# A change to a kernel

A Trainium2 kernel in raw Bass. Each change is traced through the code before it is run; then its result is given, and at the end why.

## The inputs

From the reference program:

~~~python
kernel_name = 'mk_vit_tower_cls_d2_tok_img1024_r4_85823e'
~~~

The reference program's inputs, by name, type and shape:

~~~text
x: float32 [8, 256, 64, 2]
cls_tok: float32 [1, 1, 256]
L0_tok_log_dt: float32 [256]
L0_tok_inv_A_real: float32 [256, 64]
L0_tok_A_imag: float32 [256, 64]
L0_tok_B_ri: float32 [256, 64, 2]
L0_attn_W_qkv: float32 [256, 768]
L0_attn_b_qkv: float32 [768]
L0_attn_W_proj: float32 [256, 256]
L0_attn_b_proj: float32 [256]
L0_ffn_Wr: float32 [256, 8]
L0_ffn_W1: float32 [8, 256, 384]
L0_ffn_W2: float32 [8, 384, 256]
L0_ffn_W3: float32 [8, 256, 384]
L1_attn_in_proj_w: float32 [768, 256]
L1_attn_in_proj_b: float32 [768]
L1_attn_out_proj_w: float32 [256, 256]
L1_attn_out_proj_b: float32 [256]
L1_attn_Qp_w: float32 [64, 256]
L1_attn_Qp_b: float32 [64]
L1_attn_Kp_w: float32 [64, 256]
L1_attn_Kp_b: float32 [64]
L1_attn_Vp_w: float32 [256, 256]
L1_attn_Vp_b: float32 [256]
L1_attn_lam: float32 []
L1_attn_ff1_w: float32 [1024, 256]
L1_attn_ff1_b: float32 [1024]
L1_attn_ff2_w: float32 [256, 1024]
L1_attn_ff2_b: float32 [256]
L1_attn_ln1_g: float32 [256]
L1_attn_ln1_b: float32 [256]
L1_attn_ln2_g: float32 [256]
L1_attn_ln2_b: float32 [256]
L1_ffn_w_gate: float32 [704, 256]
L1_ffn_w_up: float32 [704, 256]
L1_ffn_w_down: float32 [256, 704]
~~~

## The kernel

This version passes the check below. Parts that the changes do not touch are left out, as marked.

~~~python
import math
from contextlib import ExitStack
import concourse.bass as bass
from concourse import mybir
ALU = mybir.AluOpType
ACT = mybir.ActivationFunctionType
AX = mybir.AxisListType
F32 = mybir.dt.float32
I32 = mybir.dt.int32
U32 = mybir.dt.uint32
ds = bass.ds
P = 128
BATCH = 8
HID = 256
SEQ = 256
NST = 64
TOK = HID + 1
KC = SEQ // P
TILES = BATCH * 2 + 1
CLS = TILES - 1
LN_EPS = 1e-5
class Steps:
    def __init__(self, eng, sem, per_unit=0):
        self.eng, self.sem, self.per = eng, sem, per_unit
        self.base, self.before, self.n = 0, 0, 0
    def begin(self):
        self.before, self.n = self.base + self.n, 0
    def unit(self, u):
        self.base, self.n = self.before + u * self.per, 0
# ... lines 30 to 32 left out
        self.base, self.n = self.before + units * self.per, 0
    def __call__(self, ins):
        ins.then_inc(self.sem, 1)
        self.n += 1
        return self.base + self.n
    def wait(self):
        self.eng.wait_ge(self.sem, self.base + self.n)
# ... lines 40 to 47 left out
def clear_spent(pool, mem):
    for handle in mem["spent"]:
        pool.sem_clear(handle)
def bc(ap, axis, count):
    ap = ap.unsqueeze(axis)
    shape = list(ap.shape)
    shape[axis] = count
    return ap.broadcast_to(shape)
# ... lines 56 to 58 left out
def accurate_exp(nc, s, x, n, p):
    ts, stt = nc.vector.tensor_scalar, nc.vector.scalar_tensor_tensor
# ... lines 61 to 64 left out
    s(ts(p, n, ROUND_BIASED, None, ALU.subtract))
    s.wait()
    s(stt(x, p, -LN2_HIGH, x, ALU.mult, ALU.add))
    s.wait()
    s(stt(x, p, -LN2_LOW, x, ALU.mult, ALU.add))
    s.wait()
    s(ts(p, x, 1.0 / math.factorial(7), None, ALU.mult))
    s(ts(n.bitcast(I32), n.bitcast(I32), 23, None, ALU.logical_shift_left))
    s.wait()
    for k in range(6, 0, -1):
        s(stt(p, p, 1.0 / math.factorial(k), x, ALU.add, ALU.mult))
        s.wait()
    s(stt(x, p, 1.0, n, ALU.add, ALU.mult))
    s.wait()
def tokenizer(nc, mem, io, loads, sem, sb, pb):
# ... lines 80 to 85 left out
    x_ri, b_ri, inva, aimag, logdt, cls_tok, ident_in, x_rows = io
    h, ident = mem["h"], mem["ident"]
    zero = sb("tk_zero", [P, SEQ])
# ... lines 89 to 103 left out
    ps = pb("tk_ps", [P, 8, 512])
# ... lines 105 to 108 left out
    (loaded, x_in, vst, pst, chain, g_re, g_im, g_sb, g_ps, w16, powers16, powers_v, powers_p, powers_a, u_re, u_im,
     u_act, q_block, k_ps, k_sb, t_ps, t_sb, begun, cls_in, fetched, eye, emptied) = (sem("tk_" + n) for n in (
        "loaded", "x_in", "vst", "pst", "chain", "g_re", "g_im", "g_sb", "g_ps", "w16", "powers16", "powers_v",
        "powers_p", "powers_a", "u_re", "u_im", "u_act", "q_block", "k_ps", "k_sb", "t_ps", "t_sb", "begun", "cls_in",
        "fetched", "eye", "emptied"))
    def grid(t, j):
        return t[:, 0:t.shape[1] // j * j].rearrange("p (h j) -> p h j", j=j)
    def block_out(p, r, lo, n):
        return U[:, p, r, lo:lo + n].rearrange("p h (c a) -> p h c a", c=BATCH)[:, :, :, 1:NA]
    def temporary(t, n):
        return t[:, 0:n * BATCH * (NA - 1)].rearrange("p (h c a) -> p h c a", h=n, c=BATCH)
    def placed(c):
        return (h[:, 2 * c:2 * c + 2, :].rearrange("p q (a b) -> p q a b", b=NB),
                ps[:, c, :].rearrange("p (a q b) -> p q a b", a=NA, q=2))
    with nc.Block() as block:
        @block.sync
        def _(sp):
            sp.dma_start(decay, inva).then_inc(loaded, 16)
            for q in range(2):
                sp.dma_start(E[q * NST:(q + 1) * NST, 0, 1, :],
                             logdt[q * P:(q + 1) * P].partition_broadcast(NST)).then_inc(loaded, 16)
            sp.dma_start(frequency[:, :], aimag).then_inc(loaded, 16)
            sp.dma_start(B2[:, :, :], b_ri.rearrange("r p h -> p r h")).then_inc(x_in, 16)
            sp.dma_start(C[:, :, :, :], x_ri.rearrange("r p c h -> p r c h")).then_inc(x_in, 16)
            sp.dma_start(ident[:, :], ident_in).then_inc(x_in, 16)
            sp.wait_ge(pst, 1)
            sp.dma_start(h[0:BATCH, CLS, :], cls_tok[0, 0, :].partition_broadcast(BATCH)).then_inc(cls_in, 16)
# ... lines 136 to 145 stand in the diff
            act.wait_ge(g_im, 1)
            cp(GP[:, 1], G[:, 1], ACT.Copy).then_inc(g_ps, 1)
            act.wait_ge(g_re, 1)
            cp(G[:, 0], GP[:, 0], ACT.Copy).then_inc(g_sb, 1)
            act.wait_ge(g_sb, 1)
            def first_step(k, p):
                cp(U[:, p].rearrange("p r h (c a) -> p r h c a", c=BATCH)[:, :, :, :, 0],
                   G[:, :, :, ds(k * HB, HB)].rearrange("p q c h -> p q h c"), ACT.Copy).then_inc(u_act, 1)
            def block_powers(k, p):
                cp(QB[:, p, :, :, :], Q[:, :, ds(k * HB, HB), :], ACT.Copy).then_inc(q_block, 1)
            def take(k, p):
                act.wait_ge(k_ps, k + 1)
                cp(KT[:, :, ds(k * HB // 2, HB // 2)].rearrange("p n i -> p i n"),
# ... lines 159 to 172 left out
            for g in range(1, 8, 2):
                act.wait_ge(t_ps, g + 1)
                cp(*placed(g), ACT.Copy).then_inc(t_sb, 1)
        @block.gpsimd
        def _(pool):
            clear_spent(pool, mem)
            s = Steps(pool, pst)
            tt, ts = nc.gpsimd.tensor_tensor, nc.gpsimd.tensor_scalar
            s(nc.gpsimd.memset(h[:, CLS, :], 0.0))
            s(nc.gpsimd.memset(zero[:, :], 0.0))
            nc.gpsimd.memset(mem["eye8"][:, :, :], 0.0).then_inc(eye, 1)
            pool.wait_ge(eye, 1)
            nc.gpsimd.affine_select(out=mem["eye8"][:, :, :], in_=mem["eye8"][:, :, :], compare_op=ALU.not_equal,
                                    fill=1.0, base=0, pattern=[[1, BATCH], [-1, BATCH]], channel_multiplier=0
                                    ).then_inc(eye, 1)
            pool.wait_ge(chain, 1)
            pool.wait_ge(x_in, 3 * 16)
            cr, ci = C[:, 0], C[:, 1]
            br, bi = bc(B2[:, 0], 1, BATCH), bc(B2[:, 1], 1, BATCH)
# ... lines 192 to 205 left out
            s(tt(PA[:, 0, :, 1], a, b, ALU.subtract))
# ... lines 207 to 211 left out
            for m, j in ((1, 1), (2, 2), (4, 3)):
# ... lines 213 to 215 left out
                for q, (u, v, op) in enumerate(((wr, wi, ALU.subtract), (wi, wr, ALU.add))):
# ... lines 217 to 234 left out
            s.begin()
            s.per = 3
            def block_im(k, p, first):
# ... lines 238 to 241 left out
                g = G[:, :, :, ds(k * HB + HV, n)].rearrange("p q c h -> p q h c")
                pa = PA[:, :, ds(k * HB + HV, n), 1:NA]
                a, b = (temporary(TI[:, q], n) for q in range(2))
                s(tt(a, bc(g[:, 1], 3, NA - 1), bc(pa[:, 0], 2, BATCH), ALU.mult))
# ... lines 246 to 257 left out
        def _(dve):
            s = Steps(dve, vst)
            tt, ts, stt = nc.vector.tensor_tensor, nc.vector.tensor_scalar, nc.vector.scalar_tensor_tensor
# ... lines 261 to 312 left out
            dve.wait_ge(x_in, 3 * 16)
# ... lines 314 to 327 left out
            dve.wait_ge(g_ps, 1)
# ... lines 329 to 351 left out
            for g in range(0, 8, 2):
                dve.wait_ge(t_ps, g + 1)
                nc.vector.tensor_copy(*placed(g)).then_inc(t_sb, 1)
            dve.wait_ge(t_sb, BATCH)
        @block.tensor
        def _(pe):
            def products(k, p, first):
# ... lines 359 to 366 left out
                for i in range(HB // 2):
                    for r in range(2):
                        for j in range(2):
                            for q in range(2):
                                rows = slice(q * NST, (q + 1) * NST)
# ... lines 372 to 382 left out
            pe.wait_ge(x_in, 3 * 16)
# ... lines 384 to 391 left out
def aggregate(nc, mem, tiles=range(TILES)):
    for t in tiles:
        nc.vector.bn_aggr(mem["mv"][:, t, :], mem["bn"][:, t, :])
def reciprocal_deviation(nc, pool, mem, s, ranges=(slice(0, TILES),)):
# ... lines 396 to 403 left out
def shift(nc, pool, mem, s, ranges=(slice(0, TILES),)):
# ... lines 405 to 417 left out
def normalise(nc, mem, t, out):
    h, mv, rstd = mem["h"], mem["mv"], mem["rstd"]
    if isinstance(t, int):
        src, m, r = h[:, t, :], mv[:, t, 0:1], rstd[:, t:t + 1]
    else:
        src, m, r = h[:, ds(t, 1), :], mv[:, ds(t, 1), 0], rstd[:, ds(t, 1)]
    return nc.vector.tensor_scalar(out, src, m, r, ALU.subtract, ALU.mult)
# ... lines 425 to 427 left out
    ts = nc.vector.tensor_scalar
# ... lines 429 to 433 left out
def banded_scores(nc, s, S, T):
    tt, stt = nc.vector.tensor_tensor, nc.vector.scalar_tensor_tensor
# ... lines 436 to 442 left out
def banded_attention(nc, mem, w, loads, sem, sb, pb):
    h, ident = mem["h"], mem["ident"]
    SCALE = 0.25
    xn = sb("ba_xn", [P, 2, SEQ])
# ... lines 447 to 454 left out
    S = sb("ba_s", [P, 2, 2, TOK])
# ... lines 456 to 461 left out
    on = sb("ba_on", [P, 2, SEQ])
# ... lines 463 to 467 left out
    ps = pb("ba_ps", [P, 8, 512])
# ... lines 469 to 476 left out
    with nc.Block() as block:
        @block.sync
        def _(sp):
# ... lines 480 to 483 left out
        def _(pool):
# ... lines 485 to 490 left out
            def front(u, p):
                if not isinstance(u, int):
                    pool.wait_ge(z["k_ps"], u - 1)
                nc.gpsimd.tensor_copy(xT[:, p, :, 0:1], xTc[:, :, ds(u, 1)]).then_inc(z["xc_ready"], 1)
# ... lines 495 to 516 left out
        def _(act):
# ... lines 518 to 520 left out
            def queries(u, p):
                act.wait_ge(z["x_ps"], u + 1)
                nc.scalar.activation(xT[:, p, :, 1:TOK], ps[:, XB, :].rearrange("p (k t) -> p k t", k=KC),
                                     ACT.Copy).then_inc(z["xt_ready"], 1)
# ... lines 525 to 579 left out
        def _(dve):
            s = Steps(dve, z["vst"], 16)
            tt, ts, stt = nc.vector.tensor_tensor, nc.vector.tensor_scalar, nc.vector.scalar_tensor_tensor
# ... lines 583 to 592 left out
            normalise(nc, mem, CLS, xnc[:, :]).then_inc(z["xn_ready"], 1)
            def front(u):
# ... lines 595 to 597 left out
                normalise(nc, mem, 2 * u + 1, xn[:, 1, :]).then_inc(z["xn_ready"], 1)
            def values(u):
# ... lines 600 to 603 left out
                tt(vc[:, ds(u, 1), :], ps[:, CB, 0:SEQ], w["bv"][:, :], ALU.add).then_inc(z["v_sb"], 1)
# ... lines 605 to 674 left out
        def _(pe):
            pe.wait_ge(z["xn_ready"], 1)
# ... lines 677 to 680 left out
            def turn(u):
                pe.wait_ge(z["xn_ready"], u + 2)
# ... lines 683 to 692 left out
            def queries(u, p):
                pe.wait_ge(z["xt_ready"], u + 1)
# ... lines 695 to 715 left out
            def weighted(u, v_taken):
                pe.wait_ge(z["v_sb"], v_taken)
                pe.wait_ge(z["pt_sb"], u + 1)
                for t in range(2):
                    for c in range(2):
                        last = nc.tensor.matmul(ps[:, VB, t * SEQ:(t + 1) * SEQ], pt[:, c, t * P:(t + 1) * P],
                                                v[:, u, c, :] if isinstance(u, int) else v[:, ds(u, 1), c, :],
# ... lines 723 to 739 left out
            def body(u, p, first, more):
                pe.wait_ge(z["qk_sb"], 4 * u + 4)
                for t in range(2):
                    for k in range(KC):
                        rhs = kT[:, u, k, :] if isinstance(u, int) else kT[:, ds(u, 1), k, :]
# ... lines 745 to 781 left out
            for c in range(3):
                n, lo = (P, 1 + c * P) if c < 2 else (1, 0)
                last = nc.tensor.transpose(ps[0:n, KB, c * BATCH:(c + 1) * BATCH], E[0:BATCH, 0, 0, lo:lo + n],
# ... lines 785 to 801 left out
HIGH = 0xFFFFF000 - (1 << 32)
F32R = mybir.dt.float32r
def high_part(eng, out, src):
    return eng.tensor_scalar(out.bitcast(I32), src.bitcast(I32), HIGH, None, ALU.bitwise_and)
def split_product(nc, out, lhs, rhs, start, stop):
    for i, (a, b) in enumerate(((0, 0), (0, 1), (1, 0))):
        last = nc.tensor.matmul(out, lhs[a], rhs[b], start=start and i == 0,
                                stop=stop and i == 2)
    return last
NE, HD = 8, 384
# ... lines 812 to 817 stand in the diff
    T1 = TILES + 1
    xn = sb("ex_xn", [P, TILES, SEQ])
    xs = sb("ex_xs", [P, 2, KC, 2 * P])
    lg = sb("ex_lg", [P, TILES, NE + 6])
    top = sb("ex_top", [P, TILES, 8])
    rep = sb("ex_rep", [P, TILES, 8])
    lr = sb("ex_lr", [P, TILES, NE + 6])
    wt = sb("ex_wt", [P, TILES, NE])
    tot = sb("ex_tot", [P, TILES])
    valid = sb("ex_valid", [P, TILES])
    sel = sb("ex_sel", [P, TILES, NE])
    before = sb("ex_before", [P, P])
    ones = sb("ex_ones", [P, P])
    cnt = sb("ex_cnt", [P, NE])
# ... lines 832 to 837 stand in the diff
    owner_i = sb("ex_owner_i", [P, NT], I32)
    place = sb("ex_place", [P, TILES, NE])
    hit = sb("ex_hit", [P, TILES, NE])
    pos = sb("ex_pos", [P, 2, TILES])
    pos_i, share = mem["pos_i"], mem["share"]
    xin = sb("ex_xin", [P, XBUFS, SEQ])
    xT = sb("ex_xT", [P, 2, KC, P])
    sl = sb("ex_sl", [P, 2, HD])
    hid = sb("ex_hid", [P, 2, HD])
    hT = sb("ex_hT", [P, 2, NJ, P])
# ... lines 848 to 858 stand in the diff
    y_out = [sem("ex_y_out%d" % b) for b in range(3)]
    def rows_of(t):
        return BATCH if t == CLS else P
    with nc.Block() as block:
        @block.sync
# ... lines 864 to 881 stand in the diff
        @block.gpsimd
        def _(pool):
            s = Steps(pool, z["pst"])
            reciprocal_deviation(nc, pool, mem, s, (slice(0, 2),))
# ... lines 886 to 892 stand in the diff
            s(g.memset(valid[:, :], 1.0))
            s.wait()
            s(g.affine_select(out=before[:, :], in_=before[:, :], compare_op=ALU.is_ge, fill=0.0, base=-1,
                              pattern=[[1, P]], channel_multiplier=-1))
# ... lines 897 to 907 stand in the diff
                                         in_=xn[0:n, t, :], in_offset=None).then_inc(z["scattered"], 16)
        @block.scalar
        def _(act):
            cp = nc.scalar.activation
            for u in range(BATCH + 1):
                act.wait_ge(z["x_ps"], u + 1)
                if u >= 2:
                    act.wait_ge(z["lg_ps"], u - 1)
                cols = BATCH if u == BATCH else 2 * P
                cp(xs[:, u % 2, :, 0:cols], ps[:, XB + u % 2, :].rearrange("p (k t) -> p k t", k=KC)[:, :, 0:cols],
                   ACT.Copy).then_inc(z["xs_ready"], 1)
            act.wait_ge(z["d_ready"], 1)
            cp(wt[:, :, :], wt[:, :, :], ACT.Exp).then_inc(z["ex_ready"], 1)
            def turned(t):
                act.wait_ge(z["xt_ps"], t + 1)
                if t >= 2:
                    act.wait_ge(z["u_ps"], t - 1)
                cp(xT[:, t % 2], ps[:, XB + t % 2, 0:2 * P].rearrange("p (k t) -> p k t", k=KC), ACT.Copy
                   ).then_inc(z["xt_ready"], 1)
            def result(t):
                act.wait_ge(z["y_ps"], t + 1)
                if t >= 3:
                    act.wait_ge(y_out[t % 3], 16 * (t // 3))
                cp(y[:, t % 3, :], ps[:, YB, 0:SEQ], ACT.Copy).then_inc(z["y_ready"], 1)
            turned(0)
            for t in range(NT):
                act.wait_ge(z["g_ps"], t + 1)
# ... lines 935 to 937 left out
                if t + 1 < NT:
                    turned(t + 1)
                if t >= 1:
                    result(t - 1)
            result(NT - 1)
        @block.vector
        def _(dve):
            tt, ts, stt = nc.vector.tensor_tensor, nc.vector.tensor_scalar, nc.vector.scalar_tensor_tensor
            s = Steps(dve, z["vst"])
# ... lines 947 to 978 stand in the diff
            s(nc.vector.tensor_reduce(tot[:, :], wt[:, :, :], AX.X, ALU.add))
            s.wait()
# ... lines 981 to 1016 stand in the diff
                s(tt(hit[:, :, :], hit[:, :, :], wt[:, :, :], ALU.mult))
                s.wait()
                s(nc.vector.tensor_reduce(share[:, a, :], hit[:, :, :], AX.X, ALU.add))
                s.wait()
            def hidden(t):
                dve.wait_ge(z["u_ps"], t + 1)
                dve.wait_ge(z["sl_ready"], t + 1)
                if t >= 2:
                    dve.wait_ge(z["ht_ps"], t - 1)
# ... lines 1026 to 1032 left out
            for t in range(NT):
# ... lines 1034 to 1036 left out
            turned(NT - 1)
            s.wait()
        @block.tensor
        def _(pe):
            mm = nc.tensor.matmul
            def turn(u):
                pe.wait_ge(z["xn_ready"], u + 1)
                if u >= 2:
                    pe.wait_ge(z["xs_ready"], u - 1)
                rows, tiles = (BATCH, 1) if u == BATCH else (P, 2)
                for t in range(tiles):
                    for k in range(KC):
                        last = nc.tensor.transpose(ps[:, XB + u % 2, k * 2 * P + t * P:k * 2 * P + t * P + rows],
                                                   xn[0:rows, 2 * u + t, k * P:(k + 1) * P],
                                                   ident[0:rows, 0:rows])
# ... lines 1052 to 1075 stand in the diff
                if t >= 2:
                    pe.wait_ge(z["xt_ready"], t - 1)
                for k in range(KC):
                    last = nc.tensor.transpose(ps[:, XB + t % 2, k * P:(k + 1) * P],
                                               xin[:, t % XBUFS, k * P:(k + 1) * P], ident[:, :])
                last.then_inc(z["xt_ps"], 1)
            def up(t, m, e):
                bank, done = ((GB, "g_ps"), (UB, "u_ps"))[m]
                for k in range(KC):
                    last = mm(ps[:, bank + t % 2, 0:HD], xT[:, t % 2, k, :],
                              raw[:, ds(e, 1), m, k * HD:(k + 1) * HD], start=(k == 0), stop=(k == KC - 1))
# ... lines 1087 to 1095 left out
            def down(t, e):
# ... lines 1097 to 1099 left out
                for j in range(NJ):
                    last = mm(ps[:, YB, 0:SEQ], hT[:, t % 2, j, :], raw[:, ds(e, 1), 2, j * SEQ:(j + 1) * SEQ],
                              start=(j == 0), stop=(j == NJ - 1))
                last.then_inc(z["y_ps"], 1)
            owners = [None] * NT
            turn_rows(0)
            for t in range(NT):
                owners[t] = nc.tensor.value_load(owner_i[0:1, t:t + 1], min_val=0, max_val=NE - 1)
                if t + 1 < NT:
                    turn_rows(t + 1)
                pe.wait_ge(z["xt_ready"], t + 1)
# ... lines 1111 to 1118 left out
            turn_hidden(NT - 1)
            down(NT - 1, owners[NT - 1])
def fused_attention(nc, mem, w, d, loads, sem, sb, pb):
    ident, zt, h = mem["ident"], mem["z"], mem["h"]
    pos_i, share, y_rows = mem["pos_i"], mem["share"], d["y_rows"]
    NH, DH, R, KEEP, FILL = 16, 16, 64, 51, 5
# ... lines 1125 to 1134 left out
    xn = sb("fa_xn", [P, 2, SEQ])
# ... lines 1136 to 1174 left out
    top = sb("fa_top", [P, 8])
    rep = sb("fa_rep", [P, 8])
# ... lines 1177 to 1189 left out
    at = sb("fa_at", [P, 2, 2], U32)
# ... lines 1191 to 1193 left out
    ps = pb("fa_ps", [P, 8, 512])
# ... lines 1195 to 1212 left out
    def bank(j):
# ... lines 1214 to 1227 left out
    with nc.Block() as block:
        @block.sync
        def _(sp):
# ... lines 1231 to 1350 left out
        def _(pool):
# ... lines 1352 to 1356 left out
            def gather(out, index, done):
                g.indirect_dma_start(out=out, out_offset=None, in_=y_rows[:, :],
                                     in_offset=bass.IndirectOffsetOnAxis(ap=index, axis=0)).then_inc(z[done], 16)
            def routed_rows(u):
                if not isinstance(u, int) or u:
                    pool.wait_ge(z["mixed"], u + 1)
                g.tensor_copy(at[:, :, :], pos_i[:, :, ds(2 * u, 2)]).then_inc(z["at_ready"], 1)
# ... lines 1364 to 1368 left out
            def deviations(u):
                ps_.unit(u)
                pool.wait_ge(z["mixed"], u + 2)
                if not isinstance(u, int) or u:
                    pool.wait_ge(z["xn_ready"], u)
# ... lines 1374 to 1381 left out
                g.tensor_scalar(dev[:, 1], dev[:, 1], -1.0, None, ALU.mult).then_inc(z["norm_ready"], 1)
# ... lines 1383 to 1406 left out
            def base(u):
                pool.wait_ge(z["xn_ready"], u + 1)
                g.tensor_tensor(zt[:, ds(2 * u, 2), :], xn[:, :, :], bc(sbo[:, :], 1, 2), ALU.add
                                ).then_inc(z["zb_ready"], 1)
            def low_parts(u, p):
                pool.wait_ge(z["qh_ready"], u + 1)
                g.tensor_tensor(qhl[:, 1], qf[:, p], qhl[:, 0], ALU.subtract).then_inc(z["ql_ready"], 1)
                pool.wait_ge(z["kh_ready"], u + 1)
                g.tensor_tensor(khl[:, 1], kf[:, :, :], khl[:, 0], ALU.subtract).then_inc(z["kl_ready"], 1)
# ... lines 1416 to 1425 left out
            def class_values(u, p):
# ... lines 1427 to 1429 left out
                g.tensor_tensor(vblk[:, p, :, 0:DH], vcb[:, p, :].rearrange("k (h d) -> k h d", h=NH),
                                bc(ident[0:NH, 0:NH], 2, DH), ALU.mult).then_inc(z["vblk_ready"], 1)
            def shared_context(u, p):
# ... lines 1433 to 1436 left out
                g.tensor_copy(ccT[:, :, ds(u, 1)], cx[:, p, :, SEQ:TOK]).then_inc(z["cc_ready"], 1)
# ... lines 1438 to 1482 left out
        def _(act):
# ... lines 1484 to 1486 left out
            normalised(nc, mem, h, CLS, xnc[:, :]).then_inc(z["xnc_ready"], 1)
            def rows(u):
# ... lines 1489 to 1491 left out
                act.wait_ge(z["norm_ready"], u + 1)
# ... lines 1493 to 1495 left out
                last.then_inc(z["xn_ready"], 1)
# ... lines 1497 to 1656 left out
        def _(dve):
            tt, ts, stt = nc.vector.tensor_tensor, nc.vector.tensor_scalar, nc.vector.scalar_tensor_tensor
# ... lines 1659 to 1670 left out
            def mix_class():
                rows = slice(0, BATCH)
# ... lines 1673 to 1678 left out
                nc.vector.bn_aggr(mem["mv"][:, CLS, :], mem["bn"][:, CLS, :]).then_inc(z["mixed"], 1)
            def mix(u, part):
# ... lines 1681 to 1683 left out
                elif part == 2:
                    if not isinstance(u, int) or u:
                        dve.wait_ge(z["norm_ready"], u)
# ... lines 1687 to 1715 left out
            dve.sem_inc(z["const_ready"], 1)
# ... lines 1717 to 1759 left out
            def keep_round(s, r, src, dst, tp, rp):
# ... lines 1761 to 1768 left out
                s(nc.vector.match_replace(out=dst, in_to_replace=tp, in_values=src if r == 0 else dst,
                                          imm_value=-2.0))
# ... lines 1771 to 1901 left out
        def _(pe):
            mm = nc.tensor.matmul
            def turn_rows(u):
                pe.wait_ge(z["xn_ready"], u + 1)
# ... lines 1906 to 1912 left out
            def projected(u, j, name):
# ... lines 1914 to 1916 left out
                for c in range(KC):
                    lo = (KC * j + c) * P
# ... lines 1919 to 1943 left out
            def class_query(u):
# ... lines 1945 to 1948 left out
                mm(ps[0:1, SB + 1, 0:TOK], q2[:, 0:1], k2[:, :], start=True, stop=True).then_inc(z["cq_ps"], 1)
            def head_scores(u, p, j):
                if j == 0:
# ... lines 1952 to 1954 left out
                    if isinstance(u, int) and u == 0:
                        pe.wait_ge(z["const_ready"], 1)
# ... lines 1957 to 2161 left out
def feed_forward(nc, mem, w, weights, own, loads, sem, sb, pb):
# ... lines 2163 to 2178 left out
    ps = pb("ff_ps", [P, 8, 512])
# ... lines 2180 to 2191 left out
    with nc.Block() as block:
        @block.sync
        def _(sp):
# ... lines 2195 to 2204 left out
        def _(pool):
            s = Steps(pool, z["pst"])
            for some in (slice(0, 2), slice(2, TILES)):
                reciprocal_deviation(nc, pool, mem, s, (some,))
                shift(nc, pool, mem, s, (some,))
                pool.sem_inc(z["norm_ready"], 1)
# ... lines 2211 to 2214 left out
            def with_bias(u, p):
                pool.wait_ge(z["xn_ready"], u + 1)
# ... lines 2217 to 2255 left out
        def _(act):
            def centred(u, p):
# ... lines 2258 to 2260 left out
                normalised(nc, mem, zt, u, x[:, p, :]).then_inc(z["xn_ready"], 1)
            def turned(u, p):
# ... lines 2263 to 2266 left out
                last.then_inc(z["xt_ready"], 1)
# ... lines 2268 to 2279 left out
            act.wait_ge(z["norm_ready"], 1)
            centred(0, 0)
            centred(1, 1)
            act.wait_ge(z["norm_ready"], 2)
# ... lines 2284 to 2289 left out
        def _(dve):
            s = Steps(dve, z["vst"])
            tt, stt = nc.vector.tensor_tensor, nc.vector.scalar_tensor_tensor
# ... lines 2293 to 2337 left out
        def _(pe):
            mm = nc.tensor.matmul
            def turn(u, p):
                pe.wait_ge(z["xn_ready"], u + 1)
                if not isinstance(u, int) or u >= 2:
                    pe.wait_ge(z["xt_ready"], u - 1)
# ... lines 2344 to 2347 left out
            def hidden(u, p):
                pe.wait_ge(z["xt_ready"], u + 1)
# ... lines 2350 to 2379 left out
    ts, tt = nc.vector.tensor_scalar, nc.vector.tensor_tensor
    s(nc.vector.tensor_reduce(sc, src, AX.X, ALU.max, apply_absolute_value=True))
# ... lines 2382 to 2402 left out
def quantised_ffn(nc, mem, w, out, sem, sb, pb):
# ... lines 2404 to 2424 left out
    ps = pb("qf_ps", [P, 8, 512])
    DB, GB, TB, YB = 0, 1, 5, 7
# ... lines 2427 to 2434 left out
    def tiles(eng, body):
# ... lines 2436 to 2450 left out
    def turned_weights(j):
        bank = ps[:, 1 + j % 7, :]
# ... lines 2453 to 2461 left out
    with nc.Block() as block:
        @block.sync
        def _(sp):
            with sp.Fori(0, BATCH) as b:
                sp.wait_ge(z["h_done"], 2 * b + 2)
                sp.dma_start(out[ds(b, 1), 1:TOK, :].rearrange("b (c p) l -> p (b c) l", p=P),
                             h[:, ds(2 * b, 2), :]).then_inc(z["stored"], 16)
            sp.wait_ge(z["h_done"], TILES)
            sp.dma_start(out[:, 0, :], h[0:BATCH, CLS, :]).then_inc(z["stored"], 16)
            sp.wait_ge(z["stored"], 16 * (BATCH + 1))
        @block.gpsimd
        def _(pool):
            s = Steps(pool, z["pst"])
            for some in (slice(0, 2), slice(2, TILES)):
                reciprocal_deviation(nc, pool, mem, s, (some,))
                shift(nc, pool, mem, s, (some,))
                pool.sem_inc(z["norm_ready"], 1)
            clear_spent(pool, mem)
            def rows(u, p):
# ... lines 2481 to 2499 left out
        def _(act):
            cp = nc.scalar.activation
            def centred(u, p):
                if started(u, 2):
                    act.wait_ge(z["xg_ready"], u - 1)
                normalised(nc, mem, h, u, x[:, p, :]).then_inc(z["xn_ready"], 1)
            act.wait_ge(z["norm_ready"], 1)
            centred(0, 0)
            centred(1, 1)
            act.wait_ge(z["norm_ready"], 2)
# ... lines 2510 to 2515 left out
            def rows(u):
# ... lines 2517 to 2519 left out
                cp(xT[:, :, :], ps[:, TB + 1, XC:XC + 2 * P].rearrange("p (k t) -> p k t", k=KC), ACT.Copy
                   ).then_inc(z["xt_ready"], 1)
# ... lines 2522 to 2548 left out
        def _(dve):
# ... lines 2550 to 2570 left out
            def rows(u, p):
                dve.wait_ge(z["xn_ready"], u + 1)
# ... lines 2573 to 2607 left out
        def _(pe):
            mm = nc.tensor.matmul
# ... lines 2610 to 2629 left out
            def turn(u, p):
                pe.wait_ge(z["xq_ready"], u + 1)
                if not isinstance(u, int) or u:
                    pe.wait_ge(z["xt_ready"], u)
# ... lines 2634 to 2653 left out
            def body(u, p):
                pe.wait_ge(z["xt_ready"], u + 1)
# ... lines 2656 to 2676 left out
def vision_tower(nc, d, out):
    with ExitStack() as top:
        stages = []
        def stage(build, *args):
            ctx, mine = ExitStack(), []
            def sem(name, lasting=False):
                mine.append((top if lasting else ctx).enter_context(nc.semaphore(name)))
# ... lines 2684 to 2693 left out
        keep, _ = allocators(top)
        mem = {"h": keep("h", [P, TILES, SEQ]), "ident": keep("ident", [P, P]),
               "mv": keep("mv", [P, TILES, 2]), "bn": keep("bn", [P, TILES, 6]),
               "rstd": keep("rstd", [P, TILES]), "mhalf": keep("mhalf", [P, TILES]),
               "eye8": keep("eye8", [P, BATCH, BATCH]), "nmr": keep("nmr", [P, TILES]),
               "pos_i": keep("pos_i", [P, 2, TILES], U32), "share": keep("share", [P, 2, TILES])}
# ... lines 2700 to 2713 left out
        with ExitStack() as first:
            early, _ = allocators(first)
# ... lines 2716 to 2722 left out
            stage(tokenizer, (d["x"], d["L0_tok_B_ri"], d["L0_tok_inv_A_real"], d["L0_tok_A_imag"],
                              d["L0_tok_log_dt"], d["cls_tok"], d["ident"], d["x_rows"]), load_a)
            with ExitStack() as held:
                hold, _ = allocators(held)
                we = {"wr": hold("we_r", [P, KC, NE]), "raw": hold("we_raw", [P, NE, 3, KC * HD])}
                load_e = [(we["wr"][:, :, :], d["L0_ffn_Wr"].rearrange("(k p) e -> p k e", p=P))]
                for e in range(NE):
# ... lines 2730 to 2734 left out
        with ExitStack() as zh:
            hold, _ = allocators(zh)
# ... lines 2737 to 2741 left out
            hold, _ = allocators(zh)
            wq = {"raw": hold("wq_raw", [P, 280, BLK])}
            load_q = [(wq["raw"][:, :, :].rearrange("p b k -> p (b k)"), d["ffn_rows"])]
            with ExitStack() as ctx:
                own, _ = allocators(ctx)
# ... lines 2747 to 2758 left out
        for _, ctx in stages[-1:]:
            ctx.close()
def layouts(inputs):
# ... lines 2762 to 2772 left out
    def row_tiles(v):
        tiles = -(-v.shape[0] // P)
        wide = np.zeros((tiles * P, v.shape[1]), np.float32)
        wide[:v.shape[0]] = v
        return wide.reshape(tiles, P, -1).transpose(1, 0, 2).reshape(P, -1)
    in_w, in_b = a["L1_attn_in_proj_w"], a["L1_attn_in_proj_b"]
    d = {"qk": turned(in_w[:2 * SEQ]), "b_in": turned(in_b[:2 * SEQ].reshape(2 * KC, P)),
# ... lines 2780 to 2784 left out
         "ffn_rows": np.concatenate([row_tiles(a["L1_ffn_" + n]) for n in ("w_gate", "w_up", "w_down")], axis=1),
# ... lines 2786 to 2796 left out
    for k, v in a.items():
        if k not in d:
            d[k] = np.ascontiguousarray(v)
    return d
def kernel(**inputs):
    import concourse.bacc as bacc
    from concourse.bass_utils import run_bass_kernel_spmd
    nc = bacc.Bacc("TRN2", target_bir_lowering=False, num_devices=1)
    arrays, d = {}, {}
    for name, v in layouts(inputs).items():
        shape = v.shape if v.ndim else (1,)
# ... lines 2808 to 2814 stand in the diff
    out = nc.dram_tensor("out_0", (BATCH, TOK, SEQ), F32, kind="ExternalOutput").ap()
    vision_tower(nc, d, out)
    r = run_bass_kernel_spmd(nc, [arrays], core_ids=[0])
    return r.results[0]["out_0"]
~~~

## The check

Each version is built for the chip and then run in the instruction-level simulator with its race detector on. The run must end, and the outputs must be finite and agree with the reference within bounds. A version can fail by a data race, a semaphore race, a deadlock, NaN or inf, wrong values, a read of memory that it has not written, or a refusal by the build. The simulator fills memory that was never written with NaN and refuses most reads of bytes that still belong to an earlier tile. The race detector takes semaphore waits and drains, with what follows from them, as order. Queue order serves between TensorE's matmuls and transposes, except in the row-tile case below; on another engine it does not order a compute instruction's write after an earlier compute instruction's read, whatever the distance. It also counts as data races, when nothing orders them, two engines on one PSUM bank and 32-partition quadrant, reads included; two matmuls from different row tiles of one tiling mode into one bank and quadrant; and two Pool instructions in which different Q7 cores both read or both write the same 16 partitions, the cores being counted from each operand's start partition. A wait on an engine's compute instruction covers its earlier compute instructions. Most reads of SBUF or PSUM bytes last written under another tensor's name are refused, padding included.

## Change 1, to the kernel above

~~~diff
--- before.py
+++ after.py
@@ -136,10 +136,13 @@
             for dst, src in loads:
                 sp.dma_start(dst, src).then_inc(fetched, 16)
             sp.wait_ge(pst, 2)
-            sp.dma_start(x_rows.rearrange("(t p) l -> p t l", p=P), bc(zero[:, :], 1, NT)).then_inc(emptied, 16)
+            for lo in range(0, ROW_TILES, REGION):
+                n = min(REGION, ROW_TILES - lo)
+                sp.dma_start(x_rows[lo * P:(lo + n) * P, :].rearrange("(t p) l -> p t l", p=P), bc(zero[:, :], 1, n)
+                             ).then_inc(emptied, 16)
             sp.wait_ge(cls_in, 16)
             sp.wait_ge(fetched, 16 * len(loads))
-            sp.wait_ge(emptied, 16)
+            sp.wait_ge(emptied, 16 * -(-ROW_TILES // REGION))
         @block.scalar
         def _(act):
             cp = nc.scalar.activation
@@ -812,6 +815,9 @@
 NJ = HD // P
 NT = (2 * BATCH * TOK + NE * (P - 1)) // P
 XBUFS = 4
+REGION = -(-BATCH * TOK // P)
+SPARE = NE * REGION
+ROW_TILES = SPARE + 1
 def routed_experts(nc, mem, w, d, loads, sem, sb, pb):
     h, ident = mem["h"], mem["ident"]
     LOW, TAKEN = -3.0e38, -3.2e38
@@ -832,6 +838,9 @@
     cnti = sb("ex_cnti", [P, NE], I32)
     ends = sb("ex_ends", [P, NE])
     base = sb("ex_base", [P, NE])
+    begin = sb("ex_begin", [P, NT])
+    behind = sb("ex_behind", [P, NT, NE])
+    row_i = sb("ex_row_i", [P, NT], I32)
     nth = sb("ex_nth", [P, NT])
     past = sb("ex_past", [P, NT, NE])
     owner = sb("ex_owner", [P, NT])
@@ -848,11 +857,12 @@
     y = sb("ex_y", [P, 3, SEQ])
     raw = w["raw"]
     ps = pb("ex_ps", [P, 8, 512])
-    LB, RB = 2, 3
+    LB, RB = 4, 3
+    GROUPS = ((0, 4), (4, 8), (8, 12), (12, TILES))
     XB, GB, UB, TB, YB = 0, 2, 4, 6, 7
     x_rows, y_rows = d["x_rows"], d["y_rows"]
     names = ("norm_ready", "pst", "vst", "fetched", "xn_ready", "x_ps", "xs_ready", "lg_ps", "const_ready", "d_ready",
-             "ex_ready", "sel_ready", "rank_ps", "placed", "owned", "scattered", "xt_ps", "xt_ready", "g_ps", "u_ps",
+             "ex_ready", "sel_ready", "rank_ps", "rank_read", "placed", "owned", "scattered", "xt_ps", "xt_ready", "g_ps", "u_ps",
              "sl_ready", "hid_ready", "ht_ps", "ht_ready", "y_ps", "y_ready", "stored", "part_ready", "added", "done")
     z = {n: sem("ex_" + n, n == "scattered") for n in names}
     x_in = [sem("ex_x_in%d" % b) for b in range(XBUFS)]
@@ -864,18 +874,22 @@
         def _(sp):
             for dst, src in loads:
                 sp.dma_start(dst, src).then_inc(z["fetched"], 16)
-            sp.wait_ge(z["scattered"], 16 * 2 * TILES)
+            sp.wait_ge(z["owned"], 1)
+            rows = [None] * NT
             def load(t):
+                rows[t] = nc.sync.value_load(row_i[0:1, t:t + 1], min_val=0, max_val=SPARE * P)
+                if t == 0:
+                    sp.wait_ge(z["scattered"], 16 * 2 * TILES)
                 if t >= XBUFS:
                     sp.wait_ge(z["xt_ps"], t - XBUFS + 1)
-                sp.dma_start(xin[:, t % XBUFS, :], x_rows[t * P:(t + 1) * P, :]).then_inc(x_in[t % XBUFS], 16)
+                sp.dma_start(xin[:, t % XBUFS, :], x_rows[ds(rows[t], P), :]).then_inc(x_in[t % XBUFS], 16)
             for t in range(XBUFS):
                 load(t)
             for t in range(NT):
                 if t + XBUFS < NT:
                     load(t + XBUFS)
                 sp.wait_ge(z["y_ready"], t + 1)
-                sp.dma_start(y_rows[t * P:(t + 1) * P, :], y[:, t % 3, :]).then_inc(y_out[t % 3], 16)
+                sp.dma_start(y_rows[ds(rows[t], P), :], y[:, t % 3, :]).then_inc(y_out[t % 3], 16)
             for b in range(3):
                 sp.wait_ge(y_out[b], 16 * len(range(b, NT, 3)))
             sp.wait_ge(z["fetched"], 16 * len(loads))
@@ -886,7 +900,6 @@
             pool.sem_inc(z["norm_ready"], 1)
             reciprocal_deviation(nc, pool, mem, s, (slice(2, TILES),))
             pool.sem_inc(z["norm_ready"], 1)
-            clear_spent(pool, mem)
             g = nc.gpsimd
             s(g.memset(ones[:, :], 1.0))
             s(g.memset(before[:, :], 1.0))
@@ -897,11 +910,13 @@
             s(g.affine_select(out=valid[:, CLS:TILES], in_=valid[:, CLS:TILES], compare_op=ALU.is_ge, fill=0.0,
                               base=BATCH - 1, pattern=[[0, 1]], channel_multiplier=-1))
             s(g.iota(nth[:, :], [[1, NT]], base=0, channel_multiplier=0, allow_small_or_imprecise_dtypes=True))
+            s(g.iota(base[:, :], [[REGION * P, NE]], base=1, channel_multiplier=0, allow_small_or_imprecise_dtypes=True))
             s.wait()
             pool.sem_inc(z["const_ready"], 1)
-            pool.wait_ge(z["placed"], 1)
+            clear_spent(pool, mem)
             for t in range(TILES):
                 n = rows_of(t)
+                pool.wait_ge(z["placed"], 1 + sum(t >= hi for _, hi in GROUPS))
                 for a in range(2):
                     g.indirect_dma_start(out=x_rows[:, :],
                                          out_offset=bass.IndirectOffsetOnAxis(ap=pos_i[0:n, a, t:t + 1], axis=0),
@@ -947,32 +962,93 @@
             s(nc.vector.memset(lg[:, :, NE:NE + 6], LOW))
             s(nc.vector.memset(rep[:, :, 2:8], LOW))
             dve.wait_ge(z["norm_ready"], 1)
-            for u in range(BATCH):
+            def rows_normalised(u):
+                if u == BATCH:
+                    normalise(nc, mem, CLS, xn[:, CLS, :]).then_inc(z["xn_ready"], 1)
+                    return
+                if u == 1:
+                    dve.wait_ge(z["norm_ready"], 2)
                 normalise(nc, mem, 2 * u, xn[:, 2 * u, :])
                 normalise(nc, mem, 2 * u + 1, xn[:, 2 * u + 1, :]).then_inc(z["xn_ready"], 1)
-                if u == 0:
-                    dve.wait_ge(z["norm_ready"], 2)
-            normalise(nc, mem, CLS, xn[:, CLS, :]).then_inc(z["xn_ready"], 1)
-            dve.wait_ge(z["lg_ps"], BATCH + 1)
-            s(nc.vector.tensor_copy(lg[:, :, 0:NE], ps[:, LB, 0:TILES * NE].rearrange("p (t e) -> p t e", e=NE)))
-            s.wait()
-            for t in range(TILES):
-                s(nc.vector.max(out=top[:, t, :], in_=lg[:, t, :]))
-            s.wait()
-            s(nc.vector.tensor_copy(rep[:, :, 0:2], top[:, :, 0:2]))
+            def choose(g):
+                lo, hi = GROUPS[g]
+                dve.wait_ge(z["lg_ps"], BATCH + 1 if hi == TILES else hi // 2)
+                s(nc.vector.tensor_copy(lg[:, lo:hi, 0:NE],
+                                        ps[:, LB + g, 0:(hi - lo) * NE].rearrange("p (t e) -> p t e", e=NE)))
+                s.wait()
+                for t in range(lo, hi):
+                    s(nc.vector.max(out=top[:, t, :], in_=lg[:, t, :]))
+                s.wait()
+                s(nc.vector.tensor_copy(rep[:, lo:hi, 0:2], top[:, lo:hi, 0:2]))
+                s.wait()
+                for t in range(lo, hi):
+                    s(nc.vector.match_replace(out=lr[:, t, :], in_to_replace=rep[:, t, :], in_values=lg[:, t, :],
+                                              imm_value=TAKEN))
+                s.wait()
+                s(tt(lr[:, lo:hi, 0:NE], lr[:, lo:hi, 0:NE], lg[:, lo:hi, 0:NE], ALU.is_lt))
+                s.wait()
+                if g == 0:
+                    dve.wait_ge(z["const_ready"], 1)
+                s(tt(sel[:, lo:hi, :], lr[:, lo:hi, 0:NE], bc(valid[:, lo:hi], 2, NE), ALU.mult))
+                s.wait()
+                dve.sem_inc(z["sel_ready"], 1)
+            rank = ps[:, RB, 0:T1 * NE].rearrange("p (t e) -> p t e", e=NE)
+            def place_rows(g):
+                lo, hi = GROUPS[g]
+                dve.wait_ge(z["rank_ps"], g + 1)
+                s(tt(place[:, lo:hi, :], rank[:, lo:hi, :], bc(base[:, :], 1, hi - lo), ALU.add))
+                s.wait()
+                dve.sem_inc(z["rank_read"], 1)
+                s(tt(place[:, lo:hi, :], place[:, lo:hi, :], sel[:, lo:hi, :], ALU.mult))
+                s.wait()
+                s(nc.vector.tensor_reduce(pos[:, 0, lo:hi], place[:, lo:hi, :], AX.X, ALU.max))
+                s(nc.vector.tensor_reduce(pos[:, 1, lo:hi], place[:, lo:hi, :], AX.X, ALU.add))
+                s.wait()
+                s(tt(pos[:, 1, lo:hi], pos[:, 1, lo:hi], pos[:, 0, lo:hi], ALU.subtract))
+                s.wait()
+                s(ts(pos_i[:, :, lo:hi], pos[:, :, lo:hi], -1.0, 0.0, ALU.add, ALU.max))
+                s.wait()
+                dve.sem_inc(z["placed"], 1)
+            for u in range(4):
+                rows_normalised(u)
+            choose(0)
+            rows_normalised(4)
+            rows_normalised(5)
+            choose(1)
+            place_rows(0)
+            rows_normalised(6)
+            rows_normalised(7)
+            rows_normalised(8)
+            choose(2)
+            place_rows(1)
+            choose(3)
+            place_rows(2)
+            place_rows(3)
+            s(ts(cnti[:, :], rank[:, TILES, :], float(P - 1), None, ALU.add))
             s(tt(wt[:, :, :], lg[:, :, 0:NE], top[:, :, 0:1].broadcast_to([P, TILES, NE]), ALU.subtract))
             s.wait()
             dve.sem_inc(z["d_ready"], 1)
-            for t in range(TILES):
-                s(nc.vector.match_replace(out=lr[:, t, :], in_to_replace=rep[:, t, :], in_values=lg[:, t, :],
-                                          imm_value=TAKEN))
-            s.wait()
-            s(tt(lr[:, :, 0:NE], lr[:, :, 0:NE], lg[:, :, 0:NE], ALU.is_lt))
-            s.wait()
-            dve.wait_ge(z["const_ready"], 1)
-            s(tt(sel[:, :, :], lr[:, :, 0:NE], bc(valid[:, :], 2, NE), ALU.mult))
-            s.wait()
-            dve.sem_inc(z["sel_ready"], 1)
+            s(ts(cnti[:, :], cnti[:, :], 7, None, ALU.logical_shift_right))
+            s.wait()
+            s(nc.vector.tensor_copy(cnt[:, :], cnti[:, :]))
+            s.wait()
+            s(nc.vector.tensor_tensor_scan(ends[:, :], ones[:, 0:NE], cnt[:, :], 0.0, ALU.mult, ALU.add))
+            s.wait()
+            s(tt(past[:, :, :], bc(nth[:, :], 2, NE), bc(ends[:, :], 1, NT), ALU.is_ge))
+            s.wait()
+            s(nc.vector.tensor_reduce(owner[:, :], past[:, :, :], AX.X, ALU.add))
+            s(tt(behind[:, :, :], past[:, :, :], bc(ends[:, :], 1, NT), ALU.mult))
+            s.wait()
+            s(nc.vector.tensor_reduce(begin[:, :], behind[:, :, :], AX.X, ALU.max))
+            s(ts(owner_i[:, :], owner[:, :], float(NE - 1), None, ALU.min))
+            s.wait()
+            s(tt(begin[:, :], nth[:, :], begin[:, :], ALU.subtract))
+            s.wait()
+            s(stt(begin[:, :], owner[:, :], float(REGION), begin[:, :], ALU.mult, ALU.add))
+            s.wait()
+            s(ts(row_i[:, :], begin[:, :], float(SPARE), float(P), ALU.min, ALU.mult))
+            s.wait()
+            dve.sem_inc(z["owned"], 1)
             dve.wait_ge(z["ex_ready"], 1)
             s(tt(wt[:, :, :], wt[:, :, :], lr[:, :, 0:NE], ALU.mult))
             s.wait()
@@ -981,36 +1057,7 @@
             s(nc.vector.reciprocal(tot[:, :], tot[:, :]))
             s.wait()
             s(tt(wt[:, :, :], wt[:, :, :], bc(tot[:, :], 2, NE), ALU.mult))
-            dve.wait_ge(z["rank_ps"], 1)
-            rank = ps[:, RB, 0:T1 * NE].rearrange("p (t e) -> p t e", e=NE)
-            s(ts(cnti[:, :], rank[:, TILES, :], float(P - 1), None, ALU.add))
-            s.wait()
-            s(ts(cnti[:, :], cnti[:, :], 7, None, ALU.logical_shift_right))
-            s.wait()
-            s(nc.vector.tensor_copy(cnt[:, :], cnti[:, :]))
-            s.wait()
-            s(nc.vector.tensor_tensor_scan(ends[:, :], ones[:, 0:NE], cnt[:, :], 0.0, ALU.mult, ALU.add))
-            s.wait()
-            s(tt(base[:, :], ends[:, :], cnt[:, :], ALU.subtract))
-            s(tt(past[:, :, :], bc(nth[:, :], 2, NE), bc(ends[:, :], 1, NT), ALU.is_ge))
-            s.wait()
-            s(ts(base[:, :], base[:, :], float(P), 1.0, ALU.mult, ALU.add))
-            s(nc.vector.tensor_reduce(owner[:, :], past[:, :, :], AX.X, ALU.add))
-            s.wait()
-            s(ts(owner_i[:, :], owner[:, :], float(NE - 1), None, ALU.min))
-            s(tt(place[:, :, :], rank[:, 0:TILES, :], bc(base[:, :], 1, TILES), ALU.add))
-            s.wait()
-            dve.sem_inc(z["owned"], 1)
-            s(tt(place[:, :, :], place[:, :, :], sel[:, :, :], ALU.mult))
-            s.wait()
-            s(nc.vector.tensor_reduce(pos[:, 0, :], place[:, :, :], AX.X, ALU.max))
-            s(nc.vector.tensor_reduce(pos[:, 1, :], place[:, :, :], AX.X, ALU.add))
-            s.wait()
-            s(tt(pos[:, 1, :], pos[:, 1, :], pos[:, 0, :], ALU.subtract))
-            s.wait()
-            s(ts(pos_i[:, :, :], pos[:, :, :], -1.0, 0.0, ALU.add, ALU.max))
-            s.wait()
-            dve.sem_inc(z["placed"], 1)
+            s.wait()
             for a in range(2):
                 s(tt(hit[:, :, :], place[:, :, :], bc(pos[:, a, :], 2, NE), ALU.is_equal))
                 s.wait()
@@ -1052,24 +1099,32 @@
                 last.then_inc(z["x_ps"], 1)
             def gate(u):
                 pe.wait_ge(z["xs_ready"], u + 1)
+                g = min(u // 2, len(GROUPS) - 1)
+                bank, at = LB + g, 2 * u - GROUPS[g][0]
                 for t in range(1 if u == BATCH else 2):
                     for k in range(KC):
-                        last = mm(ps[:, LB, (2 * u + t) * NE:(2 * u + t + 1) * NE], xs[:, u % 2, k, t * P:(t + 1) * P],
+                        last = mm(ps[:, bank, (at + t) * NE:(at + t + 1) * NE], xs[:, u % 2, k, t * P:(t + 1) * P],
                                   w["wr"][:, k, :], start=(k == 0), stop=(k == KC - 1))
                 last.then_inc(z["lg_ps"], 1)
+            def ranks(g):
+                lo, hi = GROUPS[g]
+                pe.wait_ge(z["sel_ready"], g + 1)
+                if g:
+                    pe.wait_ge(z["rank_read"], g)
+                mm(ps[:, RB, lo * NE:hi * NE], before[:, :], sel[:, lo:hi, :].rearrange("p t e -> p (t e)"),
+                   start=(g == 0), stop=False, skip_group_check=True)
+                for t in range(lo, hi):
+                    rest = TILES - t
+                    last = mm(ps[:, RB, (t + 1) * NE:T1 * NE], ones[:, :], bc(sel[:, t, :], 1, rest),
+                              start=False, stop=(t == CLS), skip_group_check=True)
+                last.then_inc(z["rank_ps"], 1)
             turn(0)
             for u in range(BATCH + 1):
                 if u < BATCH:
                     turn(u + 1)
                 gate(u)
-            pe.wait_ge(z["sel_ready"], 1)
-            mm(ps[:, RB, 0:TILES * NE], before[:, :], sel[:, :, :].rearrange("p t e -> p (t e)"),
-               start=True, stop=False, skip_group_check=True)
-            for t in range(TILES):
-                rest = TILES - t
-                last = mm(ps[:, RB, (t + 1) * NE:T1 * NE], ones[:, :], bc(sel[:, t, :], 1, rest),
-                          start=False, stop=(t == CLS), skip_group_check=True)
-            last.then_inc(z["rank_ps"], 1)
+                if u >= 2 and u % 2 == 0:
+                    ranks(u // 2 - 1)
             pe.wait_ge(z["owned"], 1)
             def turn_rows(t):
                 pe.wait_ge(x_in[t % XBUFS], 16 * (t // XBUFS + 1))
@@ -2808,7 +2863,7 @@
         arrays["in_" + name] = v.reshape(shape)
         d[name] = nc.dram_tensor("in_" + name, shape, mybir.dt.from_np(v.dtype), kind="ExternalInput").ap()
     for name in ("x_rows", "y_rows"):
-        d[name] = nc.dram_tensor(name, (NT * P, SEQ), F32, kind="Internal").ap()
+        d[name] = nc.dram_tensor(name, (ROW_TILES * P, SEQ), F32, kind="Internal").ap()
     for name, shape in (("fa_qk", (2, 2, 2, 16, 16, TOK)), ("fa_sum", (4, 1056)), ("fa_rs", (4, 1056)),
                         ("fa_vc", (BATCH, 2 * SEQ)), ("fa_v2", (BATCH, P, 2, SEQ)), ("fa_s2c", (BATCH, TOK))):
         d[name] = nc.dram_tensor(name + "_rows", shape, F32, kind="Internal").ap()
~~~

### Trace

1. The hunks in order.
- Tokenizer SP: one zeroing DMA of `x_rows` becomes a loop over `REGION` tiles on `emptied`.
- Constants: `REGION`, `SPARE`, `ROW_TILES`.
- New SBUF: `begin`, `behind`, `row_i`.
- PSUM: `LB` goes from 2 to 4, with one bank per entry of `GROUPS`; new semaphore `rank_read`.
- Experts SP: `value_load` of `row_i`; loads from `x_rows` and stores to `y_rows` use `ds(rows[t], P)`.
- Pool: `clear_spent` moves later, `base` comes from iota, and the scatter waits on `placed` per group.
- DVE: selection and placement per group, tile tables after them.
- PE: `gate` per bank, `ranks(g)` interleaved.
- DRAM: `x_rows` and `y_rows` grow to `ROW_TILES * P` rows.

2. Constants. `REGION` = ceil(2056/128) = 17, `SPARE` = 136, `ROW_TILES` = 137. `NT` = (4112 + 1016)//128 = 40. Zeroing runs lo = 0, 17, ..., 136, which is nine DMAs, the last with n = 1. The wait is 16 * 9 = 144, so every one is covered before the block ends. The slices are disjoint and end at row 17536, the tensor's size. `zero` is still guarded by `sp.wait_ge(pst, 2)`. This closes.

3. Could the interleaved PE and DVE orders deadlock?
- PE at u=2 does turn(3), gate(2), ranks(0), which needs `sel_ready` 1. DVE normalises u=0..3, then choose(0) waits `lg_ps` 2, which gates 0 and 1 supply.
- At u=4, turn(5) needs `xn_ready` 6, given by rows_normalised(5) before choose(1). choose(1) needs `lg_ps` 4, already met. ranks(1) needs `rank_read` 1 from place_rows(0), which needs `rank_ps` 1 from ranks(0).
- At u=6, turn(7) needs 8, given after place_rows(0). choose(2) needs `lg_ps` 6, met by gate(5). place_rows(1) follows and gives `rank_read` 2.
- At u=8, choose(3) needs `lg_ps` 9, met by gate(8) ahead of ranks(3). place_rows(2) gives `rank_read` 3, and ranks(3) frees place_rows(3).
No cycle exists.

4. Do the logits banks collide? Gates 0-1 write bank 4, 2-3 bank 5, 4-5 bank 6, 6-8 bank 7. choose(g) reads bank 4+g only after its own gates; later gates use other banks. At u=8, `at` = 16 - 12 = 4, and five tiles fill 40 columns, matching `(hi - lo) * NE`. Each tile's `start=True` clears bits, but earlier tiles of the bank are finished and keep their data, as the Trainium skill's PSUM page states. Closed.

5. Is the rank accumulation still right? ranks(0) starts with columns 0:32 and clears bank 3's bits. The ones matmul at t=0 covers 8:144: it adds on 8:32 and overwrites 32:144, setting bits there. ranks(1) then adds `before` on 32:64 with `start=False`, which is the sum required. At t=16, columns 136:144 receive the final totals. The Trainium skill permits a synchronised read in the middle of a group. DVE reads after `rank_ps`, and PE's next write waits `pe.wait_ge(z["rank_read"], g)`, incremented after `s.wait()`. The totals' read into `cnti` completes before `owned`, which PE awaits before reusing bank 3. Closed.

6. Who writes the new operands? `base` is written by iota before Pool's `s.wait()` and `const_ready`; DVE waits that in choose(0). `ones` and `before` reach PE transitively through `sel_ready`. `nth` has the same guard. DVE stages each have `s.wait()` between producer and consumer. `clear_spent` still runs in the same block, and nothing printed waits on spent handles there. The new SBUF is about 1.6 KiB per partition; the total cannot be formed.

7. Is the scatter guarded? For t=0..3 the wait is `placed` 1, for 4..7 it is 2, for 12..16 it is 4. The `xn` tiles of each group were normalised earlier on DVE, so the wait covers them. Scatter rows are base plus rank, unique per expert region, and the class tile uses only 8 rows. SP loads wait `scattered` 544 = 16 * 34. Closed.

8. Is `row_i` in range? For an owned tile, `begin` becomes nth minus the largest `ends` not beyond nth, a local index 0..16, plus 17 * owner. For nth at or past the last end, `owner` is 8, so the value is at least 136 and `ALU.min` gives 136, row 17408. 17408 + 128 = 17536 fits. The fp32 numbers are small and exact. SP and PE both wait `owned` before loading registers.

9. What happens to tiles that own nothing? All forty tiles run: `sp.dma_start(y_rows[ds(rows[t], P), :], y[:, t % 3, :])` has no condition. Every unowned tile stores to the same 128 rows from 17408. In the old code each tile had its own `y_rows[t * P:(t + 1) * P, :]`.

How many are unowned? 4112 assignments make 32.1 tiles. Rounding up over eight experts adds roughly four for ordinary routing, so about 36 are owned and about four, say 36..39, are spare. Forty are owned only if nearly every expert wastes almost a full tile. The actual routing is not printed, but two or more spares is strongly likely.

10. Is one spare store ordered before the next? Take t=36 and 37. SP waits `y_ready` 37, issues store 36, waits `y_ready` 38, issues store 37. ACT's result(37) waits `y_out[1]` >= 16 * 12, covering stores 1, 4, ..., 34. result(38) waits `y_out[2]` >= 192, covering up to store 35. result(39) waits `y_out[0]` >= 208, which does cover store 36. Thus 36, 37 and 38 have no completion order among them; SP's own `y_out` waits come only after the loop.

The Trainium skill's DMA page says two DMAs on one queue are not ordered in their writes, and only the completion semaphore orders them. The overlap is write against write in DRAM. The values are all zero products from the zero spare rows of `x_rows`, so the result would be unharmed, but the detector counts unordered accesses.

11. Could register-addressed DMAs escape? If addresses are taken as executed, the rows coincide exactly. Whether the detector resolves them so is unknown; other register-addressed stores, such as `out[ds(b, 1), 1:TOK, :]`, write distinct rows and so settle nothing.

12. Remaining places. Spare reads of `x_rows` are reads only. `y_rows` gathers use placed rows, stored by owned tiles; the class tile's padding rows hold index 0, in expert 0's region, which is stored if expert 0 has any tokens.

13. Weighing: the waits, banks and index arithmetic all close. The fault met first is the unordered overlapping stores to the spare rows of `y_rows`, dependent on at least two spare tiles, which is the likely case. A data race is the forecast.

Verdict before the run: it fails with a data race (chance of passing: 33 in 100).

### Result

The version failed with a data race.

~~~text
RaceCondition: Single-core race (core 0)
WRITE(y_rows) without proper synchronization with prior op WRITE(y_rows) that updates ex_y_out0 to 208, but this WRITE only waited on ex_y_out0 >= 192. Both are SDMA packets (numbered per (queue, engine) ring, over the whole run, in the order their producers registered them): prior is packets on HWDGE queue of SP (qSPDynamicHW) engines 0,1,2,3,4,5,6,7,8,9,10,11,12,13,14,15 (#133 on engine 0); current is packets on HWDGE queue of SP (qSPDynamicHW) engines 0,1,2,3,4,5,6,7,8,9,10,11,12,13,14,15 (#134 on engine 0): same ring (engine 0), but no packet from #133 up to (not including) #134 carries DM [cut]
Prior Instruction I-2869 :  SP DMACopy wait:S[ex_y_ready]>=37 out=[dt.float32@y_rows_set:R[SP_tmp_2812][[256, 128], [1, 256]], R64[SP_bcreg1_lo:SP_bcreg1_hi]] in=[dt.float32@ex_y_set:[[768, 128], [1, 256]], R64[SP_bcreg1_lo:SP_bcreg1_hi]] queue=qSPDynamicHW mode=Copy oob_is_err=True cce_op=AluOpType.bypass single_packet=False ant_dge_precooked=True  update:S[ex_y_out0]+=16
Current Instruction I-2871 :  SP DMACopy wait:S[ex_y_ready]>=38 out=[dt.float32@y_rows_set:R[SP_tmp_2829][[256, 128], [1, 256]], R64[SP_bcreg1_lo:SP_bcreg1_hi]] in=[dt.float32@ex_y_set+256:[[768, 128], [1, 256]], R64[SP_bcreg1_lo:SP_bcreg1_hi]] queue=qSPDynamicHW mode=Copy oob_is_err=True cce_op=AluOpType.bypass single_packet=False ant_dge_precooked=True  update:S[ex_y_out1]+=16
~~~

## Trying a fix

Steps 9 and 10 found it: stores 36 and 37, the `ex_y_ready` 37 and 38 writes, share rows from 17408; `ex_y_out0` reaches 208 but only 192 was awaited. `ALU.min` with `SPARE` merges them. A repair can give each spare tile its own rows; at most 40 - 33 = 7 exist.

~~~diff
--- before.py
+++ after.py
@@ -818,5 +818,5 @@
 REGION = -(-BATCH * TOK // P)
 SPARE = NE * REGION
-ROW_TILES = SPARE + 1
+ROW_TILES = SPARE + NT - -(-2 * BATCH * TOK // P)
 def routed_experts(nc, mem, w, d, loads, sem, sb, pb):
     h, ident = mem["h"], mem["ident"]
@@ -878,5 +878,5 @@
             rows = [None] * NT
             def load(t):
-                rows[t] = nc.sync.value_load(row_i[0:1, t:t + 1], min_val=0, max_val=SPARE * P)
+                rows[t] = nc.sync.value_load(row_i[0:1, t:t + 1], min_val=0, max_val=(ROW_TILES - 1) * P)
                 if t == 0:
                     sp.wait_ge(z["scattered"], 16 * 2 * TILES)
@@ -1047,5 +1047,5 @@
             s(stt(begin[:, :], owner[:, :], float(REGION), begin[:, :], ALU.mult, ALU.add))
             s.wait()
-            s(ts(row_i[:, :], begin[:, :], float(SPARE), float(P), ALU.min, ALU.mult))
+            s(ts(row_i[:, :], begin[:, :], float(ROW_TILES - 1), float(P), ALU.min, ALU.mult))
             s.wait()
             dve.sem_inc(z["owned"], 1)
~~~

`ROW_TILES` becomes 143. Spare tiles have `begin` 136, 137 and on, at most 142, so every store has its own 128 rows and the last ends at row 18304, the tensor's end. Zeroing still takes nine DMAs, the last with n = 7, and its wait stays 144. No SBUF is added. The risk left is a fault that the early stop hid, such as a later gather of an unwritten row in `y_rows`; a pass is likely. Chance of passing: 85 in 100.

The patched version passed the check.

The run confirms that separate rows per spare tile remove the race; the patched version was not run on a chip. It cures the fault: the stores no longer overlap, and no wait is added. Region layout and early placement stay. It gives up DRAM, six more tiles each in `x_rows` and `y_rows`, with six more tiles to zero. The spare loads only read `x_rows`, so no other place needs mending.

## Why change 1 failed

The deciding rule: two DMA writes to the same bytes need the first one known complete before the second is issued, here by awaiting its completion semaphore. It comes from the message; the Trainium skill's DMA page agrees that one queue does not order two writes. The `y_out` waits in `result` protect the three `y` buffers, not the DRAM rows. Before the change, `y_rows[t * P:(t + 1) * P, :]` kept the stores disjoint.

On a chip only the checker's objection remains: `pos_i` never names the spare rows, so by the printed code the overlapping bytes are not read (not run).

The trace in hindsight. The forecast was right. Steps 9 and 10 decided the case, and they hold: the first names the shared rows, the second the missing completion order, for the same pair of stores that the message reports.

Step 9 estimated the number of spare tiles, since the routing is not printed; the message shows at least two. The doubt in step 11 is settled: the stores' register addresses did not hide the overlap, and the run passed once those addresses differed. The zero products in step 10 rest partly on left-out lines. Step 12's open point, row 0 of `y_rows` if expert 0 has no tokens, stays open in the patched version; the check's one set of inputs does not settle it.

To carry over. When a DMA destination changes from a loop index to a computed row, check which iterations can compute the same row, clamped ones included, and whether a completion semaphore of the earlier store is awaited before the later one.
